# A change to a kernel

A Trainium2 kernel in raw Bass. Each change is traced through the code before it is run; then its result is given, and at the end why.

## The inputs

From the reference program:

~~~python
kernel_name = 'mk_seq_postln_d1_jaxref_r8_093476'
_drawn_inputs = setup_inputs
def setup_inputs(seed: int=0):
    np.random.seed(seed)
    _w = jnp.asarray
    def _L0_attn_setup():
        import jax, jax.numpy as jnp
        import numpy as np
        HIDDEN = 256
        HEADS = 16
        HEAD_DIM = HIDDEN // HEADS
        NEG = -10000000000.0
        key = jax.random.key(seed)
        k1, k2, k3 = jax.random.split(key, 3)
        x = jax.random.normal(k1, (2, 256, HIDDEN), dtype=jnp.float32)
        w_qkv = jax.random.normal(k2, (HIDDEN, 3 * HIDDEN), dtype=jnp.float32) / np.sqrt(HIDDEN)
        w_out = jax.random.normal(k3, (HIDDEN, HIDDEN), dtype=jnp.float32) / np.sqrt(HIDDEN)
        return {'x': x, 'w_qkv': w_qkv, 'w_out': w_out}
    _L0_attn_in = _L0_attn_setup()
    def _L0_ffn_setup():
        import jax, jax.numpy as jnp
        import numpy as np
        NUM_EXPERTS = 32
        TOP_K = 4
        HIDDEN = 256
        INTER = 96
        key = jax.random.key(seed)
        k1, k2, k3, k4 = jax.random.split(key, 4)
        hidden_states = jax.random.normal(k1, (4, 64, HIDDEN), dtype=jnp.float32)
        gate = jax.random.normal(k2, (HIDDEN, NUM_EXPERTS), dtype=jnp.float32) * 0.02
        gate_up_proj = jax.random.normal(k3, (NUM_EXPERTS, HIDDEN, 2 * INTER), dtype=jnp.float32) * 0.02
        down_proj = jax.random.normal(k4, (NUM_EXPERTS, INTER, HIDDEN), dtype=jnp.float32) * 0.02
        return {'hidden_states': hidden_states, 'gate': gate, 'gate_up_proj': gate_up_proj, 'down_proj': down_proj}
    _L0_ffn_in = _L0_ffn_setup()
    _d = {'L0_attn_x': _L0_attn_in['x'], 'L0_attn_w_qkv': _L0_attn_in['w_qkv'], 'L0_attn_w_out': _L0_attn_in['w_out'], 'L0_ffn_gate': _L0_ffn_in['gate'], 'L0_ffn_gate_up_proj': _L0_ffn_in['gate_up_proj'], 'L0_ffn_down_proj': _L0_ffn_in['down_proj']}
    _x0 = _d['L0_attn_x']
    _d['L0_attn_x'] = jax.random.normal(jax.random.fold_in(jax.random.key(seed), 1), (4, 512, 256), dtype=_x0.dtype)
    del _x0
    return _d
def setup_inputs(seed=0):
    import zlib
    import numpy as np
    out = dict(_drawn_inputs(seed))
    spreads = {}
    factors = {'L0_ffn_gate': 8.0, 'L0_ffn_gate_up_proj': 8.0, 'L0_ffn_down_proj': 8.0}
    for name, (base, spread) in spreads.items():
        noise = np.random.default_rng([zlib.crc32(name.encode()), seed]).standard_normal(out[name].shape)
        drawn = base * np.exp(spread * noise) if base else spread * noise
        out[name] = jnp.asarray(drawn.astype(out[name].dtype))
    for name, factor in factors.items():
        out[name] = (out[name] * factor).astype(out[name].dtype)
    return out
~~~

## The kernel

This version passes the check below. Parts that the changes do not touch are left out, as marked.

~~~python
from contextlib import ExitStack
import concourse.bass as bass
from concourse import mybir
ALU = mybir.AluOpType
ACT = mybir.ActivationFunctionType
AX = mybir.AxisListType
F32 = mybir.dt.float32
BF16 = mybir.dt.bfloat16
I32 = mybir.dt.int32
B, S, D = 4, 512, 256
H, HD = 16, 16
NE, FF = 32, 96
NT = B * S // 128
EPS = 1e-5
RG = 3
LAG = 4
NPT = 4
TOPK = 4
TILES = B * S * TOPK // 128 + NE - 1
CAP = B * S + 128
ROW = D + 4
NXG = 14
WROW = 4 * FF + D
PE_MASKED = 28
WEIGHTS = ((0, 3, 75), (3, 3, 80), (6, 3, 120), (9, 3, 125), (12, 3, 130), (15, 4, 142), (19, 3, 145), (22, 3, 160),
           (25, 3, 163), (28, 4, 165))
NY = 6
PADDING = 1 << 20
LN_EXP_SET = 6
PAIRS = 8 * B
SPLITS = ((0, 3, 0), (48, 2, 1), (80, 1, 2))
QUADS = PAIRS // 2
PV_TILES = [(0,), (1,), (3, 2)]
ACT_FILLS = range(20, 32)
TOGETHER = 8
CONSTS = ("ones", "idf1", "idf", "mneg0", "mneg", "idb", "low", "ui1", "ui", "iot", "jcol", "ds", "onef",
          "pad0", "pad", "xp0", "v1")
READY = {name: n + 1 for n, name in enumerate(CONSTS)}
MISC = ("xt", "qk", "v", "xg", "wot", "wog", "sendmax", "norm", "att", "proj", "place", "count", "ends", "table")
def make_plan():
    plan = [("inputs",), ("x", 1)]
    rows, placed = [], set()
    agenda = []
    def put(slot, *units):
        agenda.extend((slot, u) for u in units)
        agenda.sort(key=lambda entry: entry[0])
    def follow(slot, u):
# ... lines 48 to 67 left out
        elif u[0] == "route":
            assert all(r[1] >= u[1] or r[3] for r in rows), "weights of rows that are still to come"
    def run_slot(slot, most):
        due = [entry for entry in agenda if entry[0] <= slot]
        for entry in due:
            if entry[1][0] in MISC:
                if not most:
                    continue
                most -= 1
            agenda.remove(entry)
            follow(slot, entry[1])
# ... lines 79 to 104 left out
    for lo, n, slot in WEIGHTS:
# ... lines 106 to 135 left out
    plan += [("rows", B - 1, q, k) for q in range(2) for k in range(TOPK)]
    plan += [("fill", 0)]
    plan += [("count",), ("ends",), ("table",)]
    plan += [("rows", B - 1, q, k) for q in range(2, 4) for k in range(TOPK)]
    plan += [("fill", n) for n in range(ACT_FILLS[0], NE, 4)]
    return plan
class Steps:
    def __init__(self):
        self.n = 0
    def one(self):
        self.n += 1
        return 1
def build(nc, x, w_qkv, w_out, gate, gup, dwn, out):
    ctx = ExitStack()
    with ctx:
        def sb(name, shape, dt):
            return ctx.enter_context(nc.sbuf_tensor(name, shape, dt))
        def sem(name):
            return ctx.enter_context(nc.semaphore(name))
        base = (nc.sbuf_base + 63) // 64 * 64
        region = 159 * 1024
        sb("region", [128, (region + 64) // 4], F32)
        place = [base]
        def at(name, shape, dt):
            n = 2 if dt == BF16 else 4
            for d in shape[1:]:
                n *= d
            t = nc.alloc_sbuf_tensor_at(name, shape, dt, offset=place[0])
            place[0] += (n + 63) // 64 * 64
            assert place[0] <= base + region, (name, place[0] - base)
            return t
        X = sb("X", [128, NT, D], F32)
        GT = sb("GT", [128, 2, NE], F32)
        MX = sb("MX", [128, 4, 4, 4], F32)
        NM = sb("NM", [16, 2, 2, 128], BF16)
        ST = sb("ST", [128, NT, 6], F32)
        MV = sb("MV", [128, NT, 2], F32)
        RS = sb("RS", [128, NT], F32)
        RZ = sb("RZ", [128, NT], F32)
        VE = sb("VE", [128, NT], F32)
        idf = sb("idf", [128, 128], F32)
        idb = sb("idb", [128, 128], BF16)
        mneg = sb("mneg", [128, 2, 128], BF16)
        XL = sb("XL", [128, B, 4, NE], F32)
        CS = sb("CS", [128, NE], F32)
        WOT = sb("WOT", [128, 2, D], F32)
        XP = sb("XP", [128, 4, TOPK, ROW], F32)
        LG = sb("LG", [128, 4, NE], F32)
        T8 = sb("T8", [128, 4, 8], F32)
        IX = sb("IX", [128, 4, 8], mybir.dt.uint32)
        IE = sb("IE", [128, 16], F32)
        OH = sb("OH", [128, 16, NE], F32)
        MB = sb("MB", [128, NT, NE], BF16)
        POS = sb("POS", [128, 4, NE], F32)
        BASE = sb("BASE", [128, 2, NE], F32)
        RF = sb("RF", [128, 16], F32)
        RI = sb("RI", [128, 2, 16], I32)
        EW = sb("EW", [128, 4, TOPK], F32)
        SW = sb("SW", [128, 4], F32)
        DS = sb("DS", [128, NT * TOPK], I32)
        iot = sb("iot", [128, NE], F32)
        jcol = sb("jcol", [128, 1], F32)
        ones = sb("ones", [128, 128], BF16)
        low = sb("low", [128, 128], BF16)
        ui = sb("ui", [NE, 2 * NE], BF16)
        onef = sb("onef", [128, 128], F32)
        pad = sb("pad", [128, ROW], F32)
        NC = sb("NC", [NE, 1], F32)
        NI = sb("NI", [NE, 2], I32)
        NB = sb("NB", [NE, 128], BF16)
        EN = sb("EN", [128, 2 * NE], F32)
        JK = sb("JK", [128, 2, NE], F32)
        TF = sb("TF", [128, 6], F32)
        TI = sb("TI", [2, 128], I32)
        FI = sb("FI", [1, NE], I32)
        DM = sb("DM", [1, 1], F32)
        W = at("W", [128, NE * WROW], F32)
        w_end = place[0]
        place[0] = base + 6 * WROW * 4
        XT = at("XT", [128, 2, 2, S], F32)
        WQ = at("WQ", [128, 2, 3 * D], F32)
        PA = at("PA", [128, 2, 3, 512], BF16)
        RE = at("RE", [128, 2, 512], F32)
        QS, KS, V = [None] * RG, [None] * RG, [None] * 2
# ... lines 220 to 223 left out
        place[0] = max(place[0], w_end)
# ... lines 225 to 227 left out
        pt_at = place[0]
        PT = at("PT", [128, NPT, 5, 512], F32)
        AT = at("AT", [128, 2, 512], F32)
        AN = at("AN", [128, 4, D], F32)
        WO = at("WO", [128, 2, D + NE], F32)
        RAW = at("RAW", [128, 2, 512], F32)
        SM = at("SM", [128, 2, 16], F32)
        place[0] = pt_at
        XG = at("XG", [128, NXG, ROW], F32)
        XGT = at("XGT", [128, 2, 2, 128], F32)
        SG = at("SG", [128, 2, FF], F32)
        HH = at("HH", [128, 2, FF], F32)
        HT = at("HT", [FF, 2, 128], F32)
        Y = at("Y", [128, NY, D], F32)
        place[0] = base
        YL = at("YL", [128, NT // 2, 2, TOPK, D], F32)
        PS = ctx.enter_context(nc.psum_tensor("PS", [128, 8, 512], F32))
        SC = nc.dram_tensor("scratch_qk", [2, B, 2, 3, HD, 8, S], BF16)
        XS = nc.dram_tensor("scratch_slots", [NE * CAP + 128, ROW], F32)
        YK = nc.dram_tensor("scratch_y", [B * S * TOPK, D], F32)
# ... lines 248 to 250 left out
        ykr = YK[:, :].rearrange("(t p k) d -> p t k d", p=128, k=TOPK)
        plan = make_plan()
        rank = {}
        kinds = {}
# ... lines 255 to 269 left out
        consts = sem("consts")
        x_in = [sem(f"x_in{b}") for b in range(B)]
        wq_in, one_in, wo_in, gt_in, spare_in = (sem(n) for n in ("wq_in", "one_in", "wo_in", "gt_in", "spare_in"))
        w_in = sem("w_in")
# ... lines 274 to 283 left out
        top_diff, top_exp, top_mask = sem("top_diff"), sem("top_exp"), sem("top_mask")
        row_of, fill_at = sem("row_of"), sem("fill_at")
        xp_row, xp_weight, xp_index = sem("xp_row"), sem("xp_weight"), sem("xp_index")
        xs_out = [sem(f"xs_out{q}") for q in range(4)]
        fill_out = [sem(f"fill_out{n}") for n in range(NE)]
        tile_at = sem("tile_at")
        dve_step, act_step, pool_step = sem("dve_step"), sem("act_step"), sem("pool_step")
# ... lines 291 to 295 left out
        yk_out = [sem(f"yk_out{r}") for r in range(NY)]
# ... lines 297 to 299 left out
        def full(u):
            k, n = bank[u]
            return misc_full[k], n + 1
        def free(u):
            k, n = bank[u]
            return misc_free[k], n + 1
        def wait_misc(e, u):
            k, n = bank[u]
            if n:
                e.wait_ge(misc_free[k], n)
        def wait_const(e, *names):
            e.wait_ge(consts, max(READY[n] for n in names))
        def wait_st_group(e, g):
            if g >= 0:
                e.wait_ge(st_full, 20 * (g + 1))
        def wait_pv(e, p):
            if p >= 0:
                e.wait_ge(pv_full, p // 2 + 1)
        def wait_rows(e, b, q):
            if b:
                e.wait_ge(xs_out[q], 64 * b)
        def wait_all_rows(e):
            for q in range(4):
                e.wait_ge(xs_out[q], 64 * B)
        def pair_scores(u, h0, whole, both, two):
            if u < 2:
                return [(h0 + u, whole, 0)]
            if u < 4:
                return [(h0 + u - 2, both, 0), (h0 + u - 2, 3 - whole, 384)]
            return [(h0, two, 0), (h0 + 1, two, 256)]
        def row_values(engine, row):
            return nc.values_load_multi_w_load_instructions(
                row, engines=[engine], min_val=0, max_val=NE * CAP,
                skip_runtime_bounds_check_because="counts of rows and experts bound what the tables hold")[1]
        block = ctx.enter_context(nc.Block())
        @block.sync
        def _(e):
            slot = {}
            def load_tile(j):
                if j < NE:
                    e.wait_ge(fill_out[j], 16)
                if j >= NXG:
                    e.wait_ge(yk_out[(j - NXG) % NY], 16 * ((j - NXG) // NY + 1))
                if j % TOGETHER == 0:
                    slot.update(zip(range(j, j + TOGETHER),
                                    row_values(mybir.EngineType.SP, TI[0:1, j:min(j + TOGETHER, TILES)])))
                e.dma_start(XG[:, j % NXG, :], XS[bass.ds(slot[j], 128), :]).then_inc(xg_in[j % NXG], 16)
            for u in plan:
                kind, a = u[0], u[1:]
# ... lines 349 to 413 left out
                elif kind == "fill" and a[0] == 0:
                    e.wait_ge(fill_at, 1)
                    for n in range(0, ACT_FILLS[0], 4):
                        for q, v in enumerate(row_values(mybir.EngineType.SP, FI[0:1, n:n + 4])):
                            e.dma_start(XS[bass.ds(v, 128), :], pad[:, :]).then_inc(fill_out[n + q], 16)
            e.wait_ge(tile_at, 3)
            e.wait_ge(spare_in, 16)
            wait_all_rows(e)
            wait_pv(e, PAIRS - 1)
            for j in range(TILES):
# ... lines 424 to 434 left out
        def _(e):
            for u in plan:
# ... lines 437 to 600 left out
                elif kind == "ends":
                    wait_misc(e, u)
                    wait_const(e, "ui")
                    e.wait_ge(tile_at, 1)
                    e.matmul(PS[:, k, 0:2 * NE], NB[:, :], ui[:, :], start=True, stop=True).then_inc(done, 1)
                elif kind == "table":
# ... lines 607 to 610 left out
            def stage_a(j):
                if j >= 2:
                    e.wait_ge(xgt_out, j - 1)
                e.wait_ge(xg_in[j % NXG], 16 * (j // NXG + 1))
                for c in range(2):
                    t = e.transpose(PS[:, j % 2, 128 * c:128 * c + 128],
                                    XG[:, j % NXG, 128 * c:128 * c + 128], idf[:, :])
                t.then_inc(xgt_full, 1)
            def load_experts(j):
                reg.update(zip(range(j, j + TOGETHER),
                               nc.values_load_multi_w_load_instructions(
                                   TI[1:2, j:min(j + TOGETHER, TILES)], engines=[mybir.EngineType.PE], min_val=0,
                                   max_val=(NE - 1) * WROW,
                                   skip_runtime_bounds_check_because="an expert's number is kept below their count")[1]))
            def stage_b(j):
                if j >= 2:
                    e.wait_ge(hh_out, j - 1)
                e.wait_ge(xgt_out, j + 1)
                for c in range(2):
                    t = e.matmul(PS[:, 2 + j % 2, 0:2 * FF], XGT[:, j % 2, c, :],
                                 W[:, bass.ds(reg[j] + 2 * FF * c, 2 * FF)], start=(c == 0), stop=(c == 1))
                t.then_inc(gu_full, 1)
                if (j + 1) % TOGETHER == 0:
                    load_experts(j + 1)
            def stage_c(j):
                if j >= 2:
                    e.wait_ge(ht_out, j - 1)
                e.wait_ge(hh_out, j + 1)
                e.transpose(PS[0:FF, 4 + j % 2, 0:128], HH[:, j % 2, :], idf[:, :]).then_inc(ht_full, 1)
            def stage_d(j):
                if j >= 2:
                    e.wait_ge(y_out, j - 1)
                e.wait_ge(ht_out, j + 1)
                e.matmul(PS[:, 6 + j % 2, 0:D], HT[:, j % 2, :], W[0:FF, bass.ds(reg[j] + 4 * FF, D)],
                         start=True, stop=True).then_inc(y_full, 1)
            e.wait_ge(tile_at, 3)
            e.wait_ge(max_free, 5 * PAIRS)
            e.wait_ge(st_exp, 5 * PAIRS)
            e.wait_ge(raw_out, QUADS)
            load_experts(0)
            for i in range(TILES + 3):
                if i < TILES:
                    stage_a(i)
                if i == 1:
                    e.wait_ge(w_in, 48 * kinds["w"])
                if 0 <= i - 1 < TILES:
                    stage_b(i - 1)
                if 0 <= i - 2 < TILES:
                    stage_c(i - 2)
                if 0 <= i - 3:
                    stage_d(i - 3)
            e.wait_ge(hh_out, TILES)
            for n in range(NT // 2):
                k = n % 4
# ... lines 665 to 673 left out
        def _(e):
            step = Steps()
            def table_set():
                e.add_instruction(mybir.InstLoadActFuncSet(
                    name=nc.get_next_instruction_name(), engine=mybir.EngineType.Activation,
                    act_func_set_id=LN_EXP_SET, ins=[], outs=[]))
            def inverse_deviation(n, t, tiles):
                y = RS[:, t:t + tiles]
                e.wait_ge(ln_var, n)
                e.activation(y, VE[:, t:t + tiles], ACT.Ln).then_inc(act_step, step.one())
                e.wait_ge(act_step, step.n)
                e.activation(y, y, ACT.Exp, scale=-0.5).then_inc(ln_rs, 1)
            def scale_rows(n, t, tiles):
                e.wait_ge(ln_bias, n)
                for q in range(tiles):
                    e.activation(X[:, t + q, :], X[:, t + q, :], ACT.Identity, bias=RZ[:, t + q:t + q + 1],
                                 scale=RS[:, t + q:t + q + 1]).then_inc(ln_out, 1)
            table_set()
            for u in plan:
# ... lines 693 to 766 left out
                elif kind == "fill" and a[0] in ACT_FILLS:
                    n, = a
                    e.wait_ge(fill_at, 1)
                    wait_const(e, "pad")
                    for q, v in enumerate(row_values(mybir.EngineType.Activation, FI[0:1, n:n + 4])):
                        e.dma_start(XS[bass.ds(v, 128), :], pad[:, :]).then_inc(fill_out[n + q], 16)
            e.activation(DM[:, :], idf[0:1, 0:1], ACT.Silu)
            def stage_b(j):
                e.wait_ge(gu_full, j + 1)
                if j >= 2:
                    e.wait_ge(hh_out, j - 1)
                e.activation(SG[:, j % 2, :], PS[:, 2 + j % 2, 0:FF], ACT.Silu).then_inc(sg_out, 1)
            def stage_c(j):
                e.wait_ge(ht_full, j + 1)
                if j >= 2:
                    e.wait_ge(y_full, j - 1)
                e.activation(HT[:, j % 2, :], PS[0:FF, 4 + j % 2, 0:128], ACT.Copy).then_inc(ht_out, 1)
            def stage_d(j):
                e.wait_ge(y_full, j + 1)
                if j >= NY:
                    e.wait_ge(yk_out[j % NY], 16 * (j // NY))
                e.activation(Y[:, j % NY, :], PS[:, 6 + j % 2, 0:D], ACT.Copy).then_inc(y_out, 1)
            for i in range(TILES + 3):
                if 0 <= i - 1 < TILES:
                    stage_b(i - 1)
                if 0 <= i - 2 < TILES:
                    stage_c(i - 2)
                if 0 <= i - 3:
                    stage_d(i - 3)
# ... lines 796 to 802 left out
        def _(e):
            step = Steps()
            def variance(t, signal, value):
                e.wait_ge(signal, value)
                for q in range(2):
                    e.bn_stats(ST[:, t + q, :], X[:, t + q, :]).then_inc(dve_step, step.one())
                e.wait_ge(dve_step, step.n)
                for q in range(2):
                    e.bn_aggr(MV[:, t + q, :], ST[:, t + q, :]).then_inc(dve_step, step.one())
                e.wait_ge(dve_step, step.n)
                e.tensor_scalar(VE[:, t:t + 2], MV[:, t:t + 2, 1], EPS, None, ALU.add).then_inc(ln_var, 1)
# ... lines 814 to 830 left out
            for u in plan:
# ... lines 832 to 852 left out
                elif kind == "max":
# ... lines 854 to 856 left out
                    M = MX[:, s % 4, :, :]
# ... lines 858 to 982 left out
                elif kind == "count":
# ... lines 984 to 989 left out
                    e.tensor_copy(NC[:, 0:1], NI[:, 1:2]).then_inc(dve_step, step.one())
                    e.wait_ge(dve_step, step.n)
                    wait_const(e, "ui")
                    e.tensor_scalar(NB[:, :], ones[0:NE, :], NC[:, 0:1], None, ALU.mult).then_inc(tile_at, 1)
                elif kind == "ends":
                    e.wait_ge(*full(u))
                    e.tensor_copy(EN[:, :], PS[:, k, 0:2 * NE]).then_inc(done, 1)
                    e.wait_ge(*free(u))
                    wait_const(e, "onef")
                    e.scalar_tensor_tensor(out=JK[:, 0, :], in0=EN[:, 0:NE], scalar=jcol[:, 0:1], in1=onef[:, 0:NE],
                                           op0=ALU.is_le, op1=ALU.mult,
                                           accum_out=TF[:, 0:1]).then_inc(dve_step, step.one())
                    e.scalar_tensor_tensor(out=JK[:, 1, :], in0=EN[:, 0:NE], scalar=jcol[:, 0:1],
                                           in1=EN[:, NE:2 * NE], op0=ALU.is_le, op1=ALU.mult,
                                           accum_out=TF[:, 1:2]).then_inc(dve_step, step.one())
                    e.wait_ge(dve_step, step.n)
                    e.tensor_tensor(TF[:, 2:3], jcol[:, :], TF[:, 1:2], ALU.subtract).then_inc(dve_step, step.one())
                    e.tensor_scalar(TF[:, 3:4], TF[:, 0:1], float(NE), 128.0, ALU.is_lt,
                                    ALU.mult).then_inc(dve_step, step.one())
                    e.wait_ge(dve_step, step.n)
                    e.tensor_tensor(TF[:, 2:3], TF[:, 2:3], TF[:, 3:4], ALU.mult).then_inc(dve_step, step.one())
                    e.wait_ge(dve_step, step.n)
                    e.scalar_tensor_tensor(out=TF[:, 4:5], in0=TF[:, 0:1], scalar=float(CAP), in1=TF[:, 2:3],
                                           op0=ALU.mult, op1=ALU.add).then_inc(dve_step, step.one())
                    e.tensor_scalar(TF[:, 5:6], TF[:, 0:1], float(NE - 1), float(WROW), ALU.min,
                                    ALU.mult).then_inc(tile_at, 1)
                elif kind == "table":
                    e.wait_ge(*full(u))
                    e.tensor_copy(TI[:, :], PS[0:2, k, 0:128]).then_inc(tile_at, 1)
            def stage_a(j):
                e.wait_ge(xgt_full, j + 1)
                if j >= 2:
                    e.wait_ge(gu_full, j - 1)
                e.tensor_copy(XGT[:, j % 2, :, :].rearrange("p c n -> p (c n)"),
                              PS[:, j % 2, 0:256]).then_inc(xgt_out, 1)
            def stage_b(j):
                e.wait_ge(sg_out, j + 1)
                if j >= 2:
                    e.wait_ge(ht_full, j - 1)
                e.scalar_tensor_tensor(out=HH[:, j % 2, :], in0=PS[:, 2 + j % 2, FF:2 * FF],
                                       scalar=XG[:, j % NXG, D:D + 1], in1=SG[:, j % 2, :], op0=ALU.mult,
                                       op1=ALU.mult).then_inc(hh_out, 1)
            for i in range(TILES + 1):
                if i < TILES:
                    stage_a(i)
                if i:
                    stage_b(i - 1)
# ... lines 1037 to 1046 left out
        def _(e):
            def wait_const_before(name):
                e.wait_ge(consts, READY[name])
# ... lines 1050 to 1063 left out
            e.affine_select(out=ui[:, NE:2 * NE], in_=ones[0:NE, 0:NE], compare_op=ALU.is_equal, fill=0.0, base=0,
                            pattern=[[1, NE]], channel_multiplier=-1).then_inc(consts, 1)
            e.iota(iot[:, :], pattern=[[1, NE]], base=0, channel_multiplier=0,
                   allow_small_or_imprecise_dtypes=True).then_inc(consts, 1)
            e.iota(jcol[:, :], pattern=[[0, 1]], base=0, channel_multiplier=1,
                   allow_small_or_imprecise_dtypes=True).then_inc(consts, 1)
# ... lines 1070 to 1074 left out
            e.memset(pad[:, D + 1:D + 2].bitcast(I32), PADDING).then_inc(consts, 1)
            e.memset(XP[:, :, :, D + 2:ROW], 0.0).then_inc(consts, 1)
            e.memset(V[0][:, :, :, HD:2 * HD], 1.0)
            e.memset(V[1][:, :, :, HD:2 * HD], 1.0).then_inc(consts, 1)
# ... lines 1079 to 1107 left out
            for j in range(TILES):
                e.wait_ge(y_out, j + 1)
                e.indirect_dma_start(
                    out=YK[:, :], out_offset=bass.IndirectOffsetOnAxis(
                        ap=XG[:, j % NXG, D + 1:D + 2].bitcast(I32), axis=0),
                    in_=Y[:, j % NY, :], in_offset=None, bounds_check=B * S * TOPK - 1,
                    oob_is_err=False).then_inc(yk_out[j % NY], 16)
# ... lines 1115 to 1118 left out
_INS = ['L0_attn_x', 'L0_attn_w_qkv', 'L0_attn_w_out', 'L0_ffn_gate', 'L0_ffn_gate_up_proj', 'L0_ffn_down_proj']
def kernel(**inputs):
# ... lines 1121 to 1126 left out
    for name in _INS:
        a = _np.ascontiguousarray(inputs[name])
        arrays[f"in_{name}_dram"] = a
        args.append(nc.dram_tensor(f"in_{name}_dram", a.shape, _mybir.dt.from_np(a.dtype), kind="ExternalInput").ap())
    args.append(nc.dram_tensor("out_0_dram", (B, S, D), F32, kind="ExternalOutput").ap())
# ... lines 1132 to 1135 left out
~~~

## The check

Each version is built for the chip and then run in the instruction-level simulator with its race detector on. The run must end, and the outputs must be finite and agree with the reference within bounds. A version can fail by a data race, a semaphore race, a deadlock, NaN or inf, wrong values, a read of memory that it has not written, or a refusal by the build. The simulator fills memory that was never written with NaN and refuses most reads of bytes that still belong to an earlier tile.

## Change 1, to the kernel above

~~~diff
--- before.py
+++ after.py
@@ -19,24 +19,24 @@
 TILES = B * S * TOPK // 128 + NE - 1
 CAP = B * S + 128
 ROW = D + 4
-NXG = 14
+NXG = 24
 WROW = 4 * FF + D
 PE_MASKED = 28
 WEIGHTS = ((0, 3, 75), (3, 3, 80), (6, 3, 120), (9, 3, 125), (12, 3, 130), (15, 4, 142), (19, 3, 145), (22, 3, 160),
            (25, 3, 163), (28, 4, 165))
-NY = 6
-PADDING = 1 << 20
+NY = 24
 LN_EXP_SET = 6
 PAIRS = 8 * B
 SPLITS = ((0, 3, 0), (48, 2, 1), (80, 1, 2))
 QUADS = PAIRS // 2
 PV_TILES = [(0,), (1,), (3, 2)]
-ACT_FILLS = range(20, 32)
+EARLY = -(-((B - 1) * S * TOPK - 127 * NE) // 128)
 TOGETHER = 8
-CONSTS = ("ones", "idf1", "idf", "mneg0", "mneg", "idb", "low", "ui1", "ui", "iot", "jcol", "ds", "onef",
+CONSTS = ("ones", "idf1", "idf", "mneg0", "mneg", "idb", "low", "ui1", "ui2", "ui", "iot", "jcol", "ds", "onef",
           "pad0", "pad", "xp0", "v1")
 READY = {name: n + 1 for n, name in enumerate(CONSTS)}
-MISC = ("xt", "qk", "v", "xg", "wot", "wog", "sendmax", "norm", "att", "proj", "place", "count", "ends", "table")
+MISC = ("xt", "qk", "v", "xg", "wot", "wog", "sendmax", "norm", "att", "proj", "place", "count", "ends", "table",
+        "ecount", "eends", "etable")
 def make_plan():
     plan = [("inputs",), ("x", 1)]
     rows, placed = [], set()
@@ -65,6 +65,10 @@
             put(slot + (6 if u[1] == B - 2 else 5), ("place", u[1]))
         elif u[0] == "place":
             placed.add(u[1])
+            if u[1] == B - 2:
+                put(slot + 1, ("ecount",))
+                put(slot + 3, ("eends",))
+                put(slot + 5, ("etable",))
         elif u[0] == "route":
             assert all(r[1] >= u[1] or r[3] for r in rows), "weights of rows that are still to come"
     def run_slot(slot, most):
@@ -133,11 +137,11 @@
             plan.append(rows.pop(0))
         run_slot(agenda[0][0], 1)
     plan += rows
+    plan += [("early",)]
     plan += [("rows", B - 1, q, k) for q in range(2) for k in range(TOPK)]
-    plan += [("fill", 0)]
+    plan += [("fill",)]
     plan += [("count",), ("ends",), ("table",)]
     plan += [("rows", B - 1, q, k) for q in range(2, 4) for k in range(TOPK)]
-    plan += [("fill", n) for n in range(ACT_FILLS[0], NE, 4)]
     return plan
 class Steps:
     def __init__(self):
@@ -197,16 +201,21 @@
         jcol = sb("jcol", [128, 1], F32)
         ones = sb("ones", [128, 128], BF16)
         low = sb("low", [128, 128], BF16)
-        ui = sb("ui", [NE, 2 * NE], BF16)
+        ui = sb("ui", [NE, 3 * NE], BF16)
         onef = sb("onef", [128, 128], F32)
         pad = sb("pad", [128, ROW], F32)
         NC = sb("NC", [NE, 1], F32)
         NI = sb("NI", [NE, 2], I32)
         NB = sb("NB", [NE, 128], BF16)
-        EN = sb("EN", [128, 2 * NE], F32)
-        JK = sb("JK", [128, 2, NE], F32)
-        TF = sb("TF", [128, 6], F32)
-        TI = sb("TI", [2, 128], I32)
+        EC = sb("EC", [NE, 1], F32)
+        EB = sb("EB", [NE, 128], BF16)
+        EU = sb("EU", [NE, 3], F32)
+        UB = sb("UB", [NE, 128], BF16)
+        EN = POS[:, :, :].rearrange("p q n -> p (q n)")
+        TF = sb("TF", [128, 8], F32)
+        ETF = sb("ETF", [128, 6], F32)
+        TI = sb("TI", [2, TILES - EARLY], I32)
+        ETI = sb("ETI", [2, EARLY], I32)
         FI = sb("FI", [1, NE], I32)
         DM = sb("DM", [1, 1], F32)
         W = at("W", [128, NE * WROW], F32)
@@ -225,30 +234,31 @@
         QS[1] = at("QS1", [128, 8, S], BF16)
         KS[1] = at("KS1", [128, 8, S], BF16)
         V[1] = at("V1", [128, 4, H, 2 * HD], F32)
-        pt_at = place[0]
         PT = at("PT", [128, NPT, 5, 512], F32)
+        at_at = place[0]
         AT = at("AT", [128, 2, 512], F32)
         AN = at("AN", [128, 4, D], F32)
         WO = at("WO", [128, 2, D + NE], F32)
         RAW = at("RAW", [128, 2, 512], F32)
         SM = at("SM", [128, 2, 16], F32)
-        place[0] = pt_at
+        place[0] = w_end
         XG = at("XG", [128, NXG, ROW], F32)
         XGT = at("XGT", [128, 2, 2, 128], F32)
         SG = at("SG", [128, 2, FF], F32)
         HH = at("HH", [128, 2, FF], F32)
         HT = at("HT", [FF, 2, 128], F32)
         Y = at("Y", [128, NY, D], F32)
+        assert place[0] <= at_at, "the buffers of the experts end before those of the last chain"
         place[0] = base
         YL = at("YL", [128, NT // 2, 2, TOPK, D], F32)
         PS = ctx.enter_context(nc.psum_tensor("PS", [128, 8, 512], F32))
         SC = nc.dram_tensor("scratch_qk", [2, B, 2, 3, HD, 8, S], BF16)
         XS = nc.dram_tensor("scratch_slots", [NE * CAP + 128, ROW], F32)
-        YK = nc.dram_tensor("scratch_y", [B * S * TOPK, D], F32)
+        YK = nc.dram_tensor("scratch_y", [B * S * TOPK + 128, D], F32)
         xr = x.rearrange("b (t p) d -> p (b t) d", p=128)
         outr = out.rearrange("b (t p) d -> p (b t) d", p=128)
         w3 = W[:, :].rearrange("p (x n) -> p x n", x=NE)
-        ykr = YK[:, :].rearrange("(t p k) d -> p t k d", p=128, k=TOPK)
+        ykr = YK[0:B * S * TOPK, :].rearrange("(t p k) d -> p t k d", p=128, k=TOPK)
         plan = make_plan()
         rank = {}
         kinds = {}
@@ -285,8 +295,8 @@
         row_of, fill_at = sem("row_of"), sem("fill_at")
         xp_row, xp_weight, xp_index = sem("xp_row"), sem("xp_weight"), sem("xp_index")
         xs_out = [sem(f"xs_out{q}") for q in range(4)]
-        fill_out = [sem(f"fill_out{n}") for n in range(NE)]
-        tile_at = sem("tile_at")
+        fill_out = sem("fill_out")
+        tile_at, early_at = sem("tile_at"), sem("early_at")
         dve_step, act_step, pool_step = sem("dve_step"), sem("act_step"), sem("pool_step")
         xg_in = [sem(f"xg_in{r}") for r in range(NXG)]
         xgt_full, xgt_out = sem("xgt_full"), sem("xgt_out")
@@ -327,22 +337,24 @@
             if u < 4:
                 return [(h0 + u - 2, both, 0), (h0 + u - 2, 3 - whole, 384)]
             return [(h0, two, 0), (h0 + 1, two, 256)]
-        def row_values(engine, row):
+        row_starts = {lo: range(lo, min(lo + TOGETHER, end)) for first, end in ((0, EARLY), (EARLY, TILES))
+                      for lo in range(first, end, TOGETHER)}
+        def table_piece(row, tiles):
+            table, first = (ETI, 0) if tiles[0] < EARLY else (TI, EARLY)
+            return table[row:row + 1, tiles[0] - first:tiles[-1] + 1 - first]
+        def row_values(engine, row, most=NE * CAP):
             return nc.values_load_multi_w_load_instructions(
-                row, engines=[engine], min_val=0, max_val=NE * CAP,
+                row, engines=[engine], min_val=0, max_val=most,
                 skip_runtime_bounds_check_because="counts of rows and experts bound what the tables hold")[1]
         block = ctx.enter_context(nc.Block())
         @block.sync
         def _(e):
             slot = {}
             def load_tile(j):
-                if j < NE:
-                    e.wait_ge(fill_out[j], 16)
                 if j >= NXG:
                     e.wait_ge(yk_out[(j - NXG) % NY], 16 * ((j - NXG) // NY + 1))
-                if j % TOGETHER == 0:
-                    slot.update(zip(range(j, j + TOGETHER),
-                                    row_values(mybir.EngineType.SP, TI[0:1, j:min(j + TOGETHER, TILES)])))
+                if j in row_starts:
+                    slot.update(zip(row_starts[j], row_values(mybir.EngineType.SP, table_piece(0, row_starts[j]))))
                 e.dma_start(XG[:, j % NXG, :], XS[bass.ds(slot[j], 128), :]).then_inc(xg_in[j % NXG], 16)
             for u in plan:
                 kind, a = u[0], u[1:]
@@ -411,16 +423,24 @@
                     for n in range(2):
                         e.dma_start(QS[g % RG][96 + n:97 + n, h0:h0 + 4, :].rearrange("p h (q c) -> p (h q) c", c=128),
                                     NM[:, s % 2, n, :]).then_inc(nm_in[s % 2], 16)
-                elif kind == "fill" and a[0] == 0:
+                elif kind == "early":
+                    e.wait_ge(*free(("etable",)))
+                    for q in range(4):
+                        wait_rows(e, B - 1, q)
+                    wait_pv(e, PAIRS - 1)
+                    for j in range(EARLY):
+                        load_tile(j)
+                elif kind == "fill":
                     e.wait_ge(fill_at, 1)
-                    for n in range(0, ACT_FILLS[0], 4):
-                        for q, v in enumerate(row_values(mybir.EngineType.SP, FI[0:1, n:n + 4])):
-                            e.dma_start(XS[bass.ds(v, 128), :], pad[:, :]).then_inc(fill_out[n + q], 16)
+                    wait_const(e, "pad")
+                    for n in range(0, NE, 4):
+                        for v in row_values(mybir.EngineType.SP, FI[0:1, n:n + 4]):
+                            e.dma_start(XS[bass.ds(v, 128), :], pad[:, :]).then_inc(fill_out, 16)
             e.wait_ge(tile_at, 3)
             e.wait_ge(spare_in, 16)
+            e.wait_ge(fill_out, 16 * NE)
             wait_all_rows(e)
-            wait_pv(e, PAIRS - 1)
-            for j in range(TILES):
+            for j in range(EARLY, TILES):
                 load_tile(j)
             for r in range(NY):
                 e.wait_ge(yk_out[r], 16 * len(range(r, TILES, NY)))
@@ -602,7 +622,27 @@
                     wait_misc(e, u)
                     wait_const(e, "ui")
                     e.wait_ge(tile_at, 1)
-                    e.matmul(PS[:, k, 0:2 * NE], NB[:, :], ui[:, :], start=True, stop=True).then_inc(done, 1)
+                    e.matmul(PS[:, k, 0:3 * NE], NB[:, :], ui[:, :], start=True, stop=True)
+                    e.matmul(PS[:, k, 3 * NE:4 * NE], UB[:, :], ui[:, NE:2 * NE], start=True,
+                             stop=True).then_inc(done, 1)
+                elif kind == "ecount":
+                    wait_misc(e, u)
+                    e.wait_ge(top_mask, B - 1)
+                    for tt in range(NT - 4):
+                        t = e.matmul(PS[0:NE, k, 0:1], MB[:, tt, :], ones[:, 0:1], start=(tt == 0),
+                                     stop=(tt == NT - 5))
+                    t.then_inc(done, 1)
+                elif kind == "eends":
+                    wait_misc(e, u)
+                    wait_const(e, "ui")
+                    e.wait_ge(early_at, 1)
+                    e.matmul(PS[:, k, 0:2 * NE], EB[:, :], ui[:, 0:2 * NE], start=True, stop=True)
+                    e.matmul(PS[0:NE, k, 2 * NE:2 * NE + 1], ui[:, 0:NE], EB[:, 0:1], start=True,
+                             stop=True).then_inc(done, 1)
+                elif kind == "etable":
+                    wait_misc(e, u)
+                    e.wait_ge(early_at, 2)
+                    e.transpose(PS[0:2, k, 0:128], ETF[:, 4:6], idf[:, :]).then_inc(done, 1)
                 elif kind == "table":
                     wait_misc(e, u)
                     e.wait_ge(tile_at, 2)
@@ -617,11 +657,8 @@
                                     XG[:, j % NXG, 128 * c:128 * c + 128], idf[:, :])
                 t.then_inc(xgt_full, 1)
             def load_experts(j):
-                reg.update(zip(range(j, j + TOGETHER),
-                               nc.values_load_multi_w_load_instructions(
-                                   TI[1:2, j:min(j + TOGETHER, TILES)], engines=[mybir.EngineType.PE], min_val=0,
-                                   max_val=(NE - 1) * WROW,
-                                   skip_runtime_bounds_check_because="an expert's number is kept below their count")[1]))
+                reg.update(zip(row_starts[j], row_values(mybir.EngineType.PE, table_piece(1, row_starts[j]),
+                                                         (NE - 1) * WROW)))
             def stage_b(j):
                 if j >= 2:
                     e.wait_ge(hh_out, j - 1)
@@ -630,7 +667,7 @@
                     t = e.matmul(PS[:, 2 + j % 2, 0:2 * FF], XGT[:, j % 2, c, :],
                                  W[:, bass.ds(reg[j] + 2 * FF * c, 2 * FF)], start=(c == 0), stop=(c == 1))
                 t.then_inc(gu_full, 1)
-                if (j + 1) % TOGETHER == 0:
+                if j + 1 in row_starts and j + 1 != EARLY:
                     load_experts(j + 1)
             def stage_c(j):
                 if j >= 2:
@@ -643,22 +680,26 @@
                 e.wait_ge(ht_out, j + 1)
                 e.matmul(PS[:, 6 + j % 2, 0:D], HT[:, j % 2, :], W[0:FF, bass.ds(reg[j] + 4 * FF, D)],
                          start=True, stop=True).then_inc(y_full, 1)
-            e.wait_ge(tile_at, 3)
+            def experts(lo, hi):
+                for i in range(lo, hi + 3):
+                    if i < hi:
+                        stage_a(i)
+                    if lo <= i - 1 < hi:
+                        stage_b(i - 1)
+                    if lo <= i - 2 < hi:
+                        stage_c(i - 2)
+                    if lo <= i - 3:
+                        stage_d(i - 3)
+            e.wait_ge(*free(("etable",)))
             e.wait_ge(max_free, 5 * PAIRS)
             e.wait_ge(st_exp, 5 * PAIRS)
             e.wait_ge(raw_out, QUADS)
+            e.wait_ge(w_in, 48 * kinds["w"])
             load_experts(0)
-            for i in range(TILES + 3):
-                if i < TILES:
-                    stage_a(i)
-                if i == 1:
-                    e.wait_ge(w_in, 48 * kinds["w"])
-                if 0 <= i - 1 < TILES:
-                    stage_b(i - 1)
-                if 0 <= i - 2 < TILES:
-                    stage_c(i - 2)
-                if 0 <= i - 3:
-                    stage_d(i - 3)
+            experts(0, EARLY)
+            e.wait_ge(tile_at, 3)
+            load_experts(EARLY)
+            experts(EARLY, TILES)
             e.wait_ge(hh_out, TILES)
             for n in range(NT // 2):
                 k = n % 4
@@ -764,12 +805,6 @@
                     wait_rows(e, b, q)
                     e.activation(XP[:, q, :, 0:D], X[:, tt, :].unsqueeze(1).broadcast_to([128, TOPK, D]),
                                  ACT.Copy).then_inc(xp_row, 1)
-                elif kind == "fill" and a[0] in ACT_FILLS:
-                    n, = a
-                    e.wait_ge(fill_at, 1)
-                    wait_const(e, "pad")
-                    for q, v in enumerate(row_values(mybir.EngineType.Activation, FI[0:1, n:n + 4])):
-                        e.dma_start(XS[bass.ds(v, 128), :], pad[:, :]).then_inc(fill_out[n + q], 16)
             e.activation(DM[:, :], idf[0:1, 0:1], ACT.Silu)
             def stage_b(j):
                 e.wait_ge(gu_full, j + 1)
@@ -786,13 +821,16 @@
                 if j >= NY:
                     e.wait_ge(yk_out[j % NY], 16 * (j // NY))
                 e.activation(Y[:, j % NY, :], PS[:, 6 + j % 2, 0:D], ACT.Copy).then_inc(y_out, 1)
-            for i in range(TILES + 3):
-                if 0 <= i - 1 < TILES:
-                    stage_b(i - 1)
-                if 0 <= i - 2 < TILES:
-                    stage_c(i - 2)
-                if 0 <= i - 3:
-                    stage_d(i - 3)
+            def experts(lo, hi):
+                for i in range(lo, hi + 3):
+                    if lo <= i - 1 < hi:
+                        stage_b(i - 1)
+                    if lo <= i - 2 < hi:
+                        stage_c(i - 2)
+                    if lo <= i - 3:
+                        stage_d(i - 3)
+            experts(0, EARLY)
+            experts(EARLY, TILES)
             table_set()
             for t in range(0, NT + 2, 2):
                 if t < NT:
@@ -987,35 +1025,78 @@
                     e.tensor_scalar(NI[:, 1:2], NI[:, 0:1], 7, None,
                                     ALU.logical_shift_right).then_inc(dve_step, step.one())
                     e.wait_ge(dve_step, step.n)
-                    e.tensor_copy(NC[:, 0:1], NI[:, 1:2]).then_inc(dve_step, step.one())
+                    e.tensor_tensor(NC[:, 0:1], NI[:, 1:2], EU[:, 2:3], ALU.subtract).then_inc(dve_step, step.one())
                     e.wait_ge(dve_step, step.n)
                     wait_const(e, "ui")
                     e.tensor_scalar(NB[:, :], ones[0:NE, :], NC[:, 0:1], None, ALU.mult).then_inc(tile_at, 1)
                 elif kind == "ends":
                     e.wait_ge(*full(u))
-                    e.tensor_copy(EN[:, :], PS[:, k, 0:2 * NE]).then_inc(done, 1)
+                    e.tensor_copy(EN[:, :], PS[:, k, 0:4 * NE]).then_inc(done, 1)
                     e.wait_ge(*free(u))
                     wait_const(e, "onef")
-                    e.scalar_tensor_tensor(out=JK[:, 0, :], in0=EN[:, 0:NE], scalar=jcol[:, 0:1], in1=onef[:, 0:NE],
-                                           op0=ALU.is_le, op1=ALU.mult,
-                                           accum_out=TF[:, 0:1]).then_inc(dve_step, step.one())
-                    e.scalar_tensor_tensor(out=JK[:, 1, :], in0=EN[:, 0:NE], scalar=jcol[:, 0:1],
-                                           in1=EN[:, NE:2 * NE], op0=ALU.is_le, op1=ALU.mult,
-                                           accum_out=TF[:, 1:2]).then_inc(dve_step, step.one())
-                    e.wait_ge(dve_step, step.n)
-                    e.tensor_tensor(TF[:, 2:3], jcol[:, :], TF[:, 1:2], ALU.subtract).then_inc(dve_step, step.one())
-                    e.tensor_scalar(TF[:, 3:4], TF[:, 0:1], float(NE), 128.0, ALU.is_lt,
+                    tiles, early = EN[:, NE:2 * NE], EN[:, 3 * NE:4 * NE]
+                    for n, (ends, sum_of) in enumerate(((0, onef[:, 0:NE]), (0, tiles), (0, early), (2, early))):
+                        e.scalar_tensor_tensor(out=OH[:, n, :], in0=EN[:, NE * ends:NE * ends + NE],
+                                               scalar=jcol[:, 0:1], in1=sum_of, op0=ALU.is_le, op1=ALU.mult,
+                                               accum_out=TF[:, n:n + 1]).then_inc(dve_step, step.one())
+                    e.wait_ge(dve_step, step.n)
+                    e.scalar_tensor_tensor(out=TF[:, 6:7], in0=jcol[:, :], scalar=TF[:, 1:2], in1=TF[:, 2:3],
+                                           op0=ALU.subtract, op1=ALU.subtract).then_inc(dve_step, step.one())
+                    e.tensor_scalar(TF[:, 7:8], TF[:, 0:1], float(NE), 128.0, ALU.is_lt,
                                     ALU.mult).then_inc(dve_step, step.one())
                     e.wait_ge(dve_step, step.n)
-                    e.tensor_tensor(TF[:, 2:3], TF[:, 2:3], TF[:, 3:4], ALU.mult).then_inc(dve_step, step.one())
-                    e.wait_ge(dve_step, step.n)
-                    e.scalar_tensor_tensor(out=TF[:, 4:5], in0=TF[:, 0:1], scalar=float(CAP), in1=TF[:, 2:3],
+                    e.scalar_tensor_tensor(out=TF[:, 6:7], in0=TF[:, 6:7], scalar=TF[:, 3:4], in1=TF[:, 7:8],
+                                           op0=ALU.add, op1=ALU.mult).then_inc(dve_step, step.one())
+                    e.wait_ge(dve_step, step.n)
+                    e.scalar_tensor_tensor(out=TF[:, 4:5], in0=TF[:, 0:1], scalar=float(CAP), in1=TF[:, 6:7],
                                            op0=ALU.mult, op1=ALU.add).then_inc(dve_step, step.one())
                     e.tensor_scalar(TF[:, 5:6], TF[:, 0:1], float(NE - 1), float(WROW), ALU.min,
                                     ALU.mult).then_inc(tile_at, 1)
+                elif kind == "ecount":
+                    e.wait_ge(*full(u))
+                    e.tensor_copy(NI[:, 0:1], PS[0:NE, k, 0:1]).then_inc(done, 1)
+                    e.wait_ge(*free(u))
+                    e.tensor_scalar(NI[:, 1:2], NI[:, 0:1], 7, None,
+                                    ALU.logical_shift_right).then_inc(dve_step, step.one())
+                    e.wait_ge(dve_step, step.n)
+                    e.tensor_copy(EC[:, 0:1], NI[:, 1:2]).then_inc(dve_step, step.one())
+                    e.wait_ge(dve_step, step.n)
+                    wait_const(e, "ui")
+                    e.tensor_scalar(EB[:, :], ones[0:NE, :], EC[:, 0:1], None, ALU.mult).then_inc(early_at, 1)
+                elif kind == "eends":
+                    e.wait_ge(*full(u))
+                    e.tensor_scalar(EU[:, 0:1], PS[0:NE, k, 2 * NE:2 * NE + 1], float(EARLY), None,
+                                    ALU.min).then_inc(dve_step, step.one())
+                    e.tensor_scalar(EU[:, 1:2], PS[0:NE, k, 2 * NE:2 * NE + 1], EC[:, 0:1], float(EARLY),
+                                    ALU.subtract, ALU.min).then_inc(dve_step, step.one())
+                    e.tensor_copy(EN[:, 0:2 * NE], PS[:, k, 0:2 * NE]).then_inc(done, 1)
+                    e.wait_ge(dve_step, step.n)
+                    e.tensor_tensor(EU[:, 2:3], EU[:, 0:1], EU[:, 1:2], ALU.subtract).then_inc(dve_step, step.one())
+                    e.wait_ge(dve_step, step.n)
+                    e.tensor_scalar(UB[:, :], ones[0:NE, :], EU[:, 2:3], None,
+                                    ALU.mult).then_inc(dve_step, step.one())
+                    e.wait_ge(*free(u))
+                    wait_const(e, "onef")
+                    for n, sum_of in enumerate((onef[:, 0:NE], EN[:, NE:2 * NE])):
+                        e.scalar_tensor_tensor(out=OH[:, n, :], in0=EN[:, 0:NE], scalar=jcol[:, 0:1], in1=sum_of,
+                                               op0=ALU.is_le, op1=ALU.mult,
+                                               accum_out=ETF[:, n:n + 1]).then_inc(dve_step, step.one())
+                    e.wait_ge(dve_step, step.n)
+                    e.scalar_tensor_tensor(out=ETF[:, 2:3], in0=jcol[:, :], scalar=ETF[:, 1:2], in1=onef[:, 0:1],
+                                           op0=ALU.subtract, op1=ALU.mult).then_inc(dve_step, step.one())
+                    e.tensor_scalar(ETF[:, 3:4], ETF[:, 0:1], float(CAP), None,
+                                    ALU.mult).then_inc(dve_step, step.one())
+                    e.wait_ge(dve_step, step.n)
+                    e.scalar_tensor_tensor(out=ETF[:, 4:5], in0=ETF[:, 2:3], scalar=128.0, in1=ETF[:, 3:4],
+                                           op0=ALU.mult, op1=ALU.add).then_inc(dve_step, step.one())
+                    e.tensor_scalar(ETF[:, 5:6], ETF[:, 0:1], float(NE - 1), float(WROW), ALU.min,
+                                    ALU.mult).then_inc(early_at, 1)
+                elif kind == "etable":
+                    e.wait_ge(*full(u))
+                    e.tensor_copy(ETI[:, :], PS[0:2, k, 0:EARLY]).then_inc(done, 1)
                 elif kind == "table":
                     e.wait_ge(*full(u))
-                    e.tensor_copy(TI[:, :], PS[0:2, k, 0:128]).then_inc(tile_at, 1)
+                    e.tensor_copy(TI[:, :], PS[0:2, k, 0:TILES - EARLY]).then_inc(tile_at, 1)
             def stage_a(j):
                 e.wait_ge(xgt_full, j + 1)
                 if j >= 2:
@@ -1029,11 +1110,14 @@
                 e.scalar_tensor_tensor(out=HH[:, j % 2, :], in0=PS[:, 2 + j % 2, FF:2 * FF],
                                        scalar=XG[:, j % NXG, D:D + 1], in1=SG[:, j % 2, :], op0=ALU.mult,
                                        op1=ALU.mult).then_inc(hh_out, 1)
-            for i in range(TILES + 1):
-                if i < TILES:
-                    stage_a(i)
-                if i:
-                    stage_b(i - 1)
+            def experts(lo, hi):
+                for i in range(lo, hi + 1):
+                    if i < hi:
+                        stage_a(i)
+                    if i > lo:
+                        stage_b(i - 1)
+            experts(0, EARLY)
+            experts(EARLY, TILES)
             for t in range(0, NT + 2, 2):
                 if t < NT:
                     e.wait_ge(early_sum, t // 2 + 1)
@@ -1063,6 +1147,8 @@
                             pattern=[[1, NE]], channel_multiplier=-1).then_inc(consts, 1)
             e.affine_select(out=ui[:, NE:2 * NE], in_=ones[0:NE, 0:NE], compare_op=ALU.is_equal, fill=0.0, base=0,
                             pattern=[[1, NE]], channel_multiplier=-1).then_inc(consts, 1)
+            e.affine_select(out=ui[:, 2 * NE:3 * NE], in_=ones[0:NE, 0:NE], compare_op=ALU.is_gt, fill=0.0, base=0,
+                            pattern=[[1, NE]], channel_multiplier=-1).then_inc(consts, 1)
             e.iota(iot[:, :], pattern=[[1, NE]], base=0, channel_multiplier=0,
                    allow_small_or_imprecise_dtypes=True).then_inc(consts, 1)
             e.iota(jcol[:, :], pattern=[[0, 1]], base=0, channel_multiplier=1,
@@ -1072,7 +1158,8 @@
             e.memset(onef[:, :], 1.0).then_inc(consts, 1)
             e.memset(pad[:, :], 0.0).then_inc(consts, 1)
             wait_const_before("pad0")
-            e.memset(pad[:, D + 1:D + 2].bitcast(I32), PADDING).then_inc(consts, 1)
+            e.iota(pad[:, D + 1:D + 2].bitcast(I32), pattern=[[0, 1]], base=B * S * TOPK,
+                   channel_multiplier=1).then_inc(consts, 1)
             e.memset(XP[:, :, :, D + 2:ROW], 0.0).then_inc(consts, 1)
             e.memset(V[0][:, :, :, HD:2 * HD], 1.0)
             e.memset(V[1][:, :, :, HD:2 * HD], 1.0).then_inc(consts, 1)
@@ -1110,8 +1197,7 @@
                 e.indirect_dma_start(
                     out=YK[:, :], out_offset=bass.IndirectOffsetOnAxis(
                         ap=XG[:, j % NXG, D + 1:D + 2].bitcast(I32), axis=0),
-                    in_=Y[:, j % NY, :], in_offset=None, bounds_check=B * S * TOPK - 1,
-                    oob_is_err=False).then_inc(yk_out[j % NY], 16)
+                    in_=Y[:, j % NY, :], in_offset=None).then_inc(yk_out[j % NY], 16)
             for n in range(NT // 2):
                 e.wait_ge(yl_in[n], 32)
                 e.tensor_tensor(YL[:, n, :, 2, :], YL[:, n, :, 2, :], YL[:, n, :, 3, :],
~~~

### Trace

1. Hunks in order.
- Constants: NXG 14→24, NY 6→24, `PADDING` dropped, `EARLY` and constant "ui2" added, three MISC kinds added.
- Plan: ecount/eends/etable follow place(B-2); "early" precedes the last batch's rows; a single "fill".
- SBUF: `ui` widened; EC, EB, EU, UB, ETF and ETI added; EN becomes a view of POS; OH replaces JK.
- Layout: XG..Y start at `w_end`; YK gains 128 rows.
- Semaphores: one `fill_out`, new `early_at`.
- `row_starts` pieces; SP early loads and all fills.
- PE: new table matmuls, experts in two ranges, `tile_at` wait moved.
- ACT: fills removed, two ranges. DVE: early table and new formula, two ranges.
- Pool: third `ui` part, iota in pad, scatter without bounds check.

2. Is EARLY always reachable? 3·512·4 = 6144 rows; (6144−127·32)/128 = 16.25, so EARLY = 17. The sum of floor(count/128) is at least 16.25, hence at least 17. TILES = 64+31 = 95, leaving 78. Every early tile is a whole tile of rows from batches 0..2. `row_starts` is 0, 8, 16 (one tile), 17, 25, ..., 89 (six tiles). ETI slices end at 17 and TI slices at 78. `stage_b(16)` skips the load because of `j + 1 != EARLY`; `load_experts(EARLY)` supplies it. Closed.

3. Is the early table right? `ui[:,0:NE]` gives inclusive ends and the identity gives counts. ETF0 is the number of ends ≤ j and ETF1 the tiles before; slot = CAP·e + 128(j−ETF1). EU0 = min(end,17) and EU1 = min(end−EC,17), so EU2 is the number of tiles taken from each expert. The single-column matmul takes `ui[:, 0:NE]` as stationary, giving the same ends on partitions. Both matmuls are one-shot with disjoint columns in one bank; the second start clears bits and not data, and nothing accumulates afterwards.

4. Is the late table right? NC = tiles − EU2. The new select keeps n−p > 0, giving exclusive starts. For j in expert e, early summed over starts ≤ j minus early summed over ends ≤ j is exactly early[e]; empty experts contribute to both or neither. TF6 = (j−TF1−TF2+TF3)·TF7. Tiles past the end have TF0 = 32 and TF7 = 0, giving NE·CAP, the spare rows, within XS and `max_val`. Small integers are exact in bf16. The dependent DVE operations have `dve_step`, `free(u)` or `done` waits between them. The subtraction mixes int32 NI and float EU; VectorE computes in FP32 and converts integers, so the values are sound.

5. Buffer lifetimes. W ends at 81920. QS1, KS1, V1 take 24576 and PT 40960, so `at_at` = w_end+65536. The new buffers take 24960+2048+768+768+1024+24576 = 54144, so the assertion holds. XG covers QS1/KS1/V1 and 384 bytes of PT. SP waits `wait_pv(e, PAIRS - 1)`, pv_full ≥ 16, before the first XG write. PE matmuls complete in order, so the last scores are finished as well. AT, AN, WO and RAW are not overlaid, which permits the overlap with the final projection. PE waits `st_exp`, `max_free` and `raw_out`.

6. SBUF total, since it is near the limit of about 208 KiB. The region takes 162880 and the other tensors about 49740 before, so 212620. The change is −256−256 (EN, JK), +8 (TF), +24, −200 (TI), +68, +64, +4+256+12+256 = −20. With 32-byte rounding the new sum is about 212832. It fits. Semaphores: −31 fills, +10 xg_in, +18 yk_out, +1 early_at, a net −2.

7. EN over POS and JK over OH: is either live when eends runs between place(B-2) and place(B-1)? The routing lines that write and read them are left out (line 858 to 982). No printed reader contradicts the reuse; it remains a risk. On the last batch, ends comes after place(B-1).

8. PSUM: PE used to wait `tile_at` 3 before stage_a(0), so DVE had drained the table bank. Now only etable's free is awaited. Can stage_a(0) and stage_a(1), on banks 0 and 1, hit the table copy? Stage_b onwards needs `xgt_out`, which DVE raises after its table copy, so banks 2..7 are safe from it; bank 6 and 7 also need ACT's `ht_out`. Only a misc bank at 0 or 1 would collide, and the bank assignment is left out. The guards on score banks remain.

9. XS. Early loads read rows below the batch 0..2 counts, after `xs_out[q]` ≥ 192. Batch 3 scatters and fills write higher positions. Can a batch 3 increment meet 192? XP refill waits `wait_rows(e, b, q)`, so batch 2 has landed first. Late loads wait `fill_out` 16·32, the whole total of 32 DMAs, plus all rows. One shared semaphore is sound because only the total is awaited.

10. Rings. Load 24 waits yk_out[0] ≥ 16; load 94 waits yk_out[22] ≥ 16·3, the third use of that semaphore (tiles 22, 46, 70). ACT stage_d(24) waits yk_out[0] ≥ 16, and stage_d(94) waits 48 on index 22. Early loads are all below 24 and wait on no `yk_out`, so the rings cannot make "early" block the fill behind it. PE, ACT and DVE split at the same 17; every stage's counts stay continuous in j. No cycle appears.

11. YK. Padding rows now carry 8192+p, from the iota after `wait_const_before("pad0")`; SP waits "pad" before its fills. The highest row is 8319, inside 8320. Within one tile a fill lays consecutive p, so indices are unique, as the Trainium skill's "DMA: Bandwidth & Descriptors" demands. Across tiles, two padded tiles can name the same row 8192+p with different yk_out semaphores and no wait between them. That page says DMAs on one queue are not ordered, so this is a real write-write overlap. `ykr` reads only `YK[0:B * S * TOPK, :]`, so no value depends on it, and the data are finite (weight 0). Whether the detector resolves scatter rows exactly across DMAs of one Pool queue cannot be read from the printed lines. In the old form those rows were dropped as out of bounds, so its pass is no evidence.

12. Weighing. The tables, ring counts, layout and orders close. The riskiest new access by value is the early XG load over QS1/PT, closed by `wait_pv(e, PAIRS - 1)`. The remaining doubts are the dump rows of step 11, harmless to values but formally unordered, then the misc bank of step 8 and the liveness of POS/OH. The forecast is a pass, with a data race as the main alternative.

Verdict before the run: it passes the check (chance of passing: 64 in 100).

### Result

The version failed with a data race.

~~~text
RaceCondition: Single-core race (core 0)
WRITE(scratch_y) without proper synchronization with prior op WRITE(scratch_y) that updates yk_out18 to 16, but this WRITE only waited on yk_out18 >= 0. Both are SDMA packets (numbered per (queue, engine) ring, over the whole run, in the order their producers registered them): prior is packet #82 on SWDGE queue 0 (qPoolDynamic) engine 3; current is packet #84 on SWDGE queue 0 (qPoolDynamic) engine 0: different SDMA engines of one queue, and nothing but a waited semaphore orders packets across engines. Remedy: wait the earlier DMA's semaphore before issuing the later one, or keep every packet o [cut]
Prior Instruction I-11702 :  PL DMACopy out=[dt.float32@scratch_y_set:[[256, 8320], [1, 256]]] in=[dt.float32@Y_73_set+4608:[[6144, 128], [1, 256]], dt.int32@XG_68_set+4937:[[6240, 128], [1, 1]], R[Pool_last_index_11700]] queue=qPoolDynamic mode=Copy oob_is_err=True cce_op=AluOpType.bypass single_packet=False ant_dge_precooked=False  update:S[yk_out18]+=16
Current Instruction I-11710 :  PL DMACopy out=[dt.float32@scratch_y_set:[[256, 8320], [1, 256]]] in=[dt.float32@Y_73_set+5120:[[6144, 128], [1, 256]], dt.int32@XG_68_set+5457:[[6240, 128], [1, 1]], R[Pool_last_index_11708]] queue=qPoolDynamic mode=Copy oob_is_err=True cce_op=AluOpType.bypass single_packet=False ant_dge_precooked=False  update:S[yk_out20]+=16
~~~

## Trying a fix

Step 11 found this: tile 18 (`yk_out18`, the prior) and tile 20 (`yk_out20`, the current) both write dump rows of `scratch_y`. A repair must stop padding indices from writing, since spare tiles repeat them; the kernel's own bounds check did. The message is cut after its remedy begins.

~~~diff
--- before.py
+++ after.py
@@ -1198,5 +1198,6 @@
                     out=YK[:, :], out_offset=bass.IndirectOffsetOnAxis(
                         ap=XG[:, j % NXG, D + 1:D + 2].bitcast(I32), axis=0),
-                    in_=Y[:, j % NY, :], in_offset=None).then_inc(yk_out[j % NY], 16)
+                    in_=Y[:, j % NY, :], in_offset=None, bounds_check=B * S * TOPK - 1,
+                    oob_is_err=False).then_inc(yk_out[j % NY], 16)
             for n in range(NT // 2):
                 e.wait_ge(yl_in[n], 32)
~~~

Padding indices run from 8192 to 8319, all above the bound 8191, so they are dropped, while real rows up to 8191 appear once each. The rings of 24, the early table and all counts stay. The extra YK rows become unused. The risks are the boundary index 8192, which the old padding value never tried, and a later fault in the tiles after 20, such as a bank or a reused tensor in left-out lines. A pass is likely. Chance of passing: 85 in 100.

The patched version passed the check.

The run confirms that dropping the padding rows clears the race; the patched version was not run on a chip. The patch cures the fault: the contested writes are gone, with no wait added. It gives up the scatter without `bounds_check`; the early tiles and rings of 24 stay. The 128 extra rows of `YK` are left unused. "spare tiles repeat them" guesses at the left-out lines that fill the spare rows. "A repair must stop padding indices from writing" is too strict: a wait on the earlier scatter's semaphore, or dump rows that no two unordered scatters share, would also remove the race.

## Why change 1 failed

The rule comes from the message and agrees with the Trainium skill's "DMA: Bandwidth & Descriptors": only a waited semaphore orders DMAs across engines. Before the change `PADDING` lay beyond `bounds_check`, so padded rows were never written. On a chip (not run) the code shows no harm to the output: `ykr` takes only `YK[0:B * S * TOPK, :]`, so nothing printed reads the contested rows.

The trace in hindsight. Step 11 reached the fault, then left open whether the detector resolves such rows, and step 12 ranked the overlap below a pass because it is "harmless to values". The check lists a data race as a failure of its own, so harmless contents were no defence.

The overlap was practically unavoidable. The lines that compute `FI` are left out, but a fill is meant to start where an expert's rows end. If so, every expert whose count is not a multiple of 128 has a last tile that holds row 8192. `e.wait_ge(y_out, j + 1)` is the only wait in the scatter loop. It does not wait for an earlier scatter, and the reuse of a `Y` slot brings in such a wait only 24 tiles later. Step 11's uniqueness within one tile answered only the narrower rule about indices inside one DMA. The early tiles 0 to 16 hold no padding, so the first pairs to examine were among the tiles from 17 on. The recounted layout, ring and semaphore numbers of steps 2, 5, 6, 9 and 10 hold.

To carry over. When a change turns dropped out-of-bounds scatter rows into real dump rows, check that no two unwaited DMAs can name the same dump row. A race detector objects even if nobody reads them.
